# A change to a kernel

A Trainium2 kernel in raw Bass. Each change is traced through the code before it is run; then its result is given, and at the end why.

## The inputs

The reference program's inputs, by name, type and shape:

~~~text
x: float32 [8, 256, 256]
ctx_1024: float32 [8, 256, 256]
mask_BxSxS2_ik0: int32 [8, 256, 256]
L0_xattn_Wq: float32 [256, 256]
L0_xattn_Wk: float32 [256, 256]
L0_xattn_Wv: float32 [256, 256]
L0_xattn_bv: float32 [256]
L0_xattn_Wo: float32 [256, 256]
L0_xattn_bo: float32 [256]
L0_ffn_weight: float32 [256, 256]
L1_xattn_Wq: float32 [256, 256]
L1_xattn_bq: float32 [256]
L1_xattn_Wk: float32 [256, 256]
L1_xattn_bk: float32 [256]
L1_xattn_Wv: float32 [256, 256]
L1_xattn_bv: float32 [256]
L1_xattn_Wo: float32 [256, 256]
L1_xattn_bo: float32 [256]
L1_ffn_gate_w: float32 [16, 256]
L1_ffn_w_gate: float32 [16, 256, 128]
L1_ffn_w_up: float32 [16, 256, 128]
L1_ffn_w_down: float32 [16, 128, 256]
L1_ffn_ws_gate: float32 [256, 256]
L1_ffn_ws_up: float32 [256, 256]
L1_ffn_ws_down: float32 [256, 256]
L2_xattn_Wq: float32 [256, 256]
L2_xattn_bq: float32 [256]
L2_xattn_Wk: float32 [256, 256]
L2_xattn_bk: float32 [256]
L2_xattn_Wv: float32 [256, 256]
L2_xattn_bv: float32 [256]
L2_xattn_qn_scale: float32 [256]
L2_xattn_qn_bias: float32 [256]
L2_xattn_kn_scale: float32 [256]
L2_xattn_kn_bias: float32 [256]
L2_xattn_vn_scale: float32 [256]
L2_xattn_vn_bias: float32 [256]
L2_xattn_Wo: float32 [256, 256]
L2_xattn_bo: float32 [256]
L2_ffn_w_gate: float32 [1024, 256]
L2_ffn_w_up: float32 [1024, 256]
L2_ffn_w_down: float32 [256, 1024]
L3_ffn_qweights: int32 [6, 256, 256]
L3_ffn_scales: float32 [6, 256, 16]
L3_ffn_biases: float32 [6, 256]
L3_ffn_lora_a: float32 [6, 32, 256]
L3_ffn_lora_b: float32 [6, 256, 32]
L3_ffn_ln_gamma: float32 [3, 256]
L3_ffn_ln_beta: float32 [3, 256]
~~~

## The kernel

This version passes the check below. Parts that the changes do not touch are left out, as marked.

~~~python
from contextlib import ExitStack
import concourse.bass as bass
from concourse import mybir
F32 = mybir.dt.float32
BF16 = mybir.dt.bfloat16
I32 = mybir.dt.int32
ALU = mybir.AluOpType
ACT = mybir.ActivationFunctionType
AX = mybir.AxisListType
P = 128
B, S, D = 8, 256, 256
KT = D // P
H, DH = 16, 16
NB = 2
STEPS = B // NB
TOK = NB * S
NT = TOK // P
SJ = S // P
E, TOP_K, INNER_E = 16, 2, 128
ES = E + 2
RING = 6
INNER = 1024
R_LORA = 32
GROUP = 16
NBLK = 3
HG = 4
HPG = H // HG
# ... lines 28 to 31 left out
KROWS = NSPLIT * DH
KALL = KROWS + 2
NEG = -1e30
SCALE = DH ** -0.5
ROUND = 1.5 * 2.0 ** 23
LN_EPS = 1e-5
L2_EPS = 1e-6
CLIP = 1e-5
Q_MAX = 127.0
W_L0Q, W_L0K, W_L0V, W_L0F, W_L1Q, W_L1K, W_L1V, W_L2Q, W_L2K, W_L2V = range(10)
W_QKV = ((W_L0Q, W_L0K, W_L0V), (W_L1Q, W_L1K, W_L1V), (W_L2Q, W_L2K, W_L2V))
(V_L0BV, V_L0BO, V_L1BV, V_L1BO, V_L2BQ, V_L2BK, V_L2BV, V_L2VS, V_L2VB, V_L2BO, V_L3B) = range(11)
V_BV = (V_L0BV, V_L1BV)
V_BO = (V_L0BO, V_L1BO, V_L2BO)
N_VEC = V_L3B + 6
# ... lines 47 to 51 left out
    def step(self, key):
        self.order.setdefault(key, len(self.order))
        return self.sem, self.unit
    def at(self, i, key):
        if self.known is None:
            return self.sem, 1
        done = self.unit * (self.known[key] + 1) + self.head
        return self.sem, done if i is None else i * (self.unit * len(self.known)) + done
# ... lines 60 to 62 left out
def build(nc, known, x_d, ctx_t_d, ctx_d, mask_d, mask_t_d, w_d, wo_d, vec_d, col_d, gate_d,
          expert_d, wq_gate_d, wq_up_d, wq_down_d, w3_d, scale3_d, la_d, lb_d, out_d):
    made = {}
    with ExitStack() as ctx:
        def sb(name, shape, dt=F32):
            return ctx.enter_context(nc.sbuf_tensor(name, shape, dt))
# ... lines 69 to 74 left out
        vec = sb("vec", [P, N_VEC, D])
        col = sb("col", [P, N_COL, KT])
        gate_w = sb("gate_w", [P, KT, E])
        expert = sb("expert", [P, RING, 3 * D])
# ... lines 79 to 89 left out
        ctx_t = sb("ctx_t", [P, NB, KT, S])
# ... lines 91 to 100 left out
        probs = sb("probs", [P, 2 * HPG, SJ * S])
# ... lines 102 to 126 left out
        held = sb("held", [P, 1])
        wsum = sb("wsum", [P, 3])
        w_unit = sb("w_unit", [P, 3])
        w_scale = sb("w_scale", [P, 3])
        mask_int = [hid_q[:, 2 * n:2 * n + 2, :].bitcast(I32).rearrange("p a t -> p (a t)") for n in range(2)]
        silu_g = [probs[:, n // 2, (n % 2) * S:(n % 2 + 1) * S] for n in range(4)]
        act_e = [probs[:, 2 + n // 2, (n % 2) * S:(n % 2 + 1) * S] for n in range(4)]
        hid = expert[:, :, :].rearrange("p r c -> p (r c)")
        hid = [hid[:, T * INNER:(T + 1) * INNER] for T in range(NT)]
        hid_t = [work[:, T // SJ, T % SJ, :].bitcast(BF16).rearrange("p (k t) -> p k t", k=INNER // P) for T in range(NT)]
        y_tok, v_tok = [[work[:, s, n, :].rearrange("p (a d) -> p a d", a=SJ) for s in range(NB)] for n in range(2)]
        o_tok = y_tok
        y_t = o_t = [work[:, s, 1, :].rearrange("p (k t) -> p k t", k=KT) for s in range(NB)]
        h_tok = ctx_n
        xq = [parts[:, 0, s, :, :] for s in range(NB)]
        xq_t = [parts[:, 1, s, :, :] for s in range(NB)]
        raw_w = [probs[:, 0:4, :].rearrange("p a t -> p (a t)"), probs[:, 4:8, :].rearrange("p a t -> p (a t)"),
                 work[:, :, :, :].rearrange("p a b t -> p (a b t)")]
        scale3 = k_st[:, :, :, :, :].bitcast(F32).rearrange("p s h m t -> p (s h m t)")[:, 0:KT * 6 * D].rearrange(
            "p (k n o) -> p k n o", k=KT, n=6)
        lora = q_st[:, :, :, :, :].bitcast(F32).rearrange("p s h m t -> p (s h m t)")
        la = lora[0:R_LORA, 0:6 * D].rearrange("r (n d) -> r n d", n=6)
        lb = lora[0:R_LORA, 6 * D:12 * D].rearrange("r (n d) -> r n d", n=6)
# ... lines 150 to 158 left out
        turn = {use: 0 for use in banks}
# ... lines 160 to 180 left out
        def wait_drained(eng, i, key):
            eng.wait_ge(*drained[bank_of[key]].at(i, key))
# ... lines 183 to 207 left out
        ln_done = per_stream("ln_done")
        tok_made = signal("tok_made")
# ... lines 210 to 214 left out
        v_ready = per_stream("v_ready")
# ... lines 216 to 222 left out
        silu_done = signal("silu_done")
# ... lines 224 to 229 left out
        A, B = range(NB)
        def attention(part, L, s):
            part.maxima(L, s, 0)
            yield 0
            part.rows(L, s, 0)
# ... lines 235 to 255 stand in the diff
            part.output(L, s, 1)
            yield 8
            part.values(L, s, 3)
            part.output(L, s, 2)
            yield 9
            part.output(L, s, 3)
        def beside_next(part, gap, L, s):
            if gap == 0:
                part.project_in(L, s)
# ... lines 265 to 282 stand in the diff
                part.project_in(2, s)
# ... lines 284 to 296 stand in the diff
            elif gap == 7:
                part.down(s * SJ)
            elif gap == 8:
                part.down(s * SJ + 1)
                part.ln("l3a", s)
            elif gap == 9:
                part.turn("l3a", s)
                part.q(3, s)
        def opening(part):
            part.load(A)
            part.ln("l0a", A)
            part.kv(0, A)
            part.turn("l0a", A)
            part.q(0, A)
# ... lines 311 to 323 stand in the diff
                beside_next(part, gap, 0, A)
            for gap in attention(part, 1, A):
                beside_next(part, gap, 0, B)
            for e in range(RING):
                part.expert(e)
            for gap in attention(part, 1, B):
                if gap == 0:
# ... lines 331 to 353 stand in the diff
                    part.q_turn(B)
            for gap in attention(part, 2, B):
                beside_quantised(part, gap, A)
# ... lines 357 to 426 stand in the diff
        def diag_kind(L, j):
            return 2 if L == 1 else (1 if j == 0 else 0)
# ... lines 429 to 433 left out
            return (what, L, s)
        def split_bias(what, m):
            c = C_L1BQ if what == "q" else C_L1BK
            return col[:, c, m:m + 1]
        def item_no(e, s):
            return e * NB + s
        @block.tensor
        def _(pe):
            mm = nc.tensor.matmul
            pe.wait_ge(*const_ready.at(None, "last"))
            pe.wait_ge(*abs_sum.at(None, 2))
            mm(ps[:, 0, 0:3], ones[:, :], wsum[:, :], start=True, stop=True).then_inc(*sum_all.step("all"))
            pe.wait_ge(*load["la"].at(None, 0))
            pe.wait_ge(*load["lb"].at(None, 0))
            for n in range(2 * NBLK):
# ... lines 449 to 451 left out
                for kt in range(KT):
                    last = mm(ps[:, bank, kt * D:(kt + 1) * D], la[:, n, kt * P:(kt + 1) * P], lb[:, n, :],
# ... lines 454 to 466 left out
            def token_out(key, weight, act_t):
                t = claim(pe, i, key)
                for a in range(SJ):
                    for kt in range(KT):
                        last = mm(t[:, a * D:(a + 1) * D], act_t[:, kt, a * P:(a + 1) * P], weight[:, kt, :],
                                  start=kt == 0, stop=kt == KT - 1)
                last.then_inc(*tile_filled(key))
# ... lines 474 to 498 left out
            def turn_max(L, s, hg):
                wait_drained(pe, i, ("m", L, s, hg, HPG - 1))
                t = claim(pe, i, ("t", L, s, hg), "m")
                nc.tensor.transpose(t[0:HPG * SJ, 0:P], neg_max[:, hg, :], ident[:, :]).then_inc(
# ... lines 503 to 521 left out
            def values_of(L, s, hg):
                if hg == 0:
                    if L < 2:
                        wait_drained(pe, i, ("v", L, s))
                    else:
                        pe.wait_ge(*v_ready[s].at(i, (L, s, SJ - 1)))
                t = claim(pe, i, ("o", L, s, hg), "o")
                wait_all_drained(pe, i, [("s", L, s, hg, h4) for h4 in range(HPG)])
# ... lines 530 to 543 left out
            class Part:
                def load(s):
                    pass
                masks = store = route = others = ln = quantise = expert = project_add = ffn0_add = lambda *_: None
                def kv(L, s):
                    if L == 3:
                        return
                    if L == 0:
                        pe.wait_ge(*ctx_in[s].at(i, 0))
                    if L < 2:
# ... lines 554 to 560 stand in the diff
                def turn(p, s):
                    pe.wait_ge(*ln_done[s].at(i, (p, s, SJ - 1)))
                    turn_tokens(("xt", p, s), (h_tok if p == "l3f" else xn)[:, mine(s), :])
                def q(L, s):
# ... lines 565 to 567 left out
                    if L < 2:
                        feature_out(("q", L, s), W_QKV[L][0], xn_t[:, s, :, :])
                    else:
                        token_out(("q", L, s), w[:, W_L2Q, :, :], xn_t[:, s, :, :])
                def q_turn(s):
                    pe.wait_ge(*ln_done[s].at(i, ("q", s, SJ - 1)))
                    turn_tokens(("qt", 2, s), y_tok[s])
# ... lines 575 to 582 left out
                def rows(L, s, hg):
                    turn_max(L, s, hg)
                def scores(L, s, hg):
                    for h4 in range(HPG):
                        score(L, s, hg, h4)
                def values(L, s, hg):
# ... lines 589 to 591 left out
                def project_in(L, s):
                    if L == 3:
                        return
                    wait_drained(pe, i, ("ot", L, s, HG - 1))
                    turn_tokens(("op", L, s), o_tok[s])
                def project_out(L, s):
                    pe.wait_ge(*load["wo"].at(None, 0))
                    wait_drained(pe, i, ("op", L, s))
                    token_out(("wo", L, s), wo[:, L, :, :], o_t[s])
                def ffn0(s):
                    wait_drained(pe, i, ("xt", "l0f", s))
                    token_out(("f0", s), w[:, W_L0F, :, :], xn_t[:, s, :, :])
                def logits(s):
                    wait_drained(pe, i, ("xt", "l1f", s))
                    pe.wait_ge(*load["gate"].at(None, 0))
                    t = claim(pe, i, ("logit", s))
                    for a in range(SJ):
                        for kt in range(KT):
                            last = mm(t[:, a * E:(a + 1) * E], xn_t[:, s, kt, a * P:(a + 1) * P], gate_w[:, kt, :],
                                      start=kt == 0, stop=kt == KT - 1)
                    last.then_inc(*tile_filled(("logit", s)))
                def moe():
                    moe_order(Part)
                def up(e, s):
                    wait_drained(pe, i, ("xt", "l1f", s))
                    pe.wait_ge(*expert_in[e % RING].at(i, e))
                    t = claim(pe, i, ("eu", e, s), "up")
                    for n in range(2):
                        for kt in range(KT):
                            c0 = n * D + kt * INNER_E
                            last = mm(t[:, n * S:(n + 1) * S], expert[:, e % RING, c0:c0 + INNER_E], xn_t[:, s, kt, :],
                                      start=kt == 0, stop=kt == KT - 1)
                    last.then_inc(*tile_filled(("eu", e, s)))
                def expert_down(e, s):
                    wait_drained(pe, i, ("eu", e, s))
                    t = claim(pe, i, ("ed", e, s), "down")
                    for a in range(SJ):
                        last = mm(t[:, a * D:(a + 1) * D], act_e[item_no(e, s) % 4][:, a * P:(a + 1) * P],
                                  expert[:, e % RING, 2 * D:3 * D], start=True, stop=True)
                    last.then_inc(*tile_filled(("ed", e, s)))
                def quantised(s):
                    pe.wait_ge(*xq_ready.at(i, (s, SJ - 1)))
                    t = claim(pe, i, ("xq", s)).bitcast(BF16)
# ... lines 635 to 639 left out
                def hidden(T):
                    s, a = divmod(T, SJ)
                    wait_drained(pe, i, ("xq", s))
                    for c in range(2):
                        for name, weight in (("hg", wq_gate), ("hu", wq_up)):
                            t = claim(pe, i, (name, T, c))
                            for kt in range(KT):
                                last = mm(t, xq_t[s][:, kt, a * P:(a + 1) * P], weight[:, kt, c * 512:(c + 1) * 512],
                                          start=kt == 0, stop=kt == KT - 1)
                            last.then_inc(*tile_filled((name, T, c)))
                def down(T):
# ... lines 651 to 657 left out
                    for k in range(INNER // P):
                        last = mm(t[:, 0:D], hid_t[T][:, k, :], wq_down[:, k, :], start=k == 0, stop=k == INNER // P - 1)
                    last.then_inc(*tile_filled(("hd", T)))
                def block_in(n, s):
                    if n:
                        wait_drained(pe, i, ("z", n - 1, s))
# ... lines 664 to 672 stand in the diff
            with pe.Fori(0, STEPS) as step:
                i = step
# ... lines 675 to 678 left out
        def _(act):
# ... lines 680 to 685 left out
            def split_hi(what, L, s):
# ... lines 687 to 691 left out
                if key is None:
                    nc.scalar.activation(hi, ctx_t[:, s, :, :], ACT.Copy).then_inc(*part_hi[s].step((what, L, s)))
# ... lines 694 to 717 left out
            class Part:
                def load(s):
                    pass
                def kv(L, s):
                    if L == 2:
                        return
                    if L == 0:
                        act.wait_ge(*ctx_in[s].at(i, 0))
                    split_hi("k", L, s)
                def kv_turn(s):
                    split_hi("k", 2, s)
                def turn(p, s):
# ... lines 730 to 734 left out
                def q_turn(s):
                    split_hi("q", 2, s)
                def scores(L, s, hg):
                    exps(L, s, hg)
                def values(L, s, hg):
# ... lines 740 to 742 left out
                def project_in(L, s):
                    if L < 3:
                        drain(("op", L, s), o_t[s])
                def logits(s):
                    pass
                def route(s):
                    act.wait_ge(*route.at(i, ("shift", s)))
                    nc.scalar.activation(logit[:, mine(s), :], logit[:, mine(s), :], ACT.Exp).then_inc(*route_exp.step(s))
                def moe():
                    moe_order(Part)
                def up(e, s):
                    n = item_no(e, s) % 4
                    if (e - 2) >= 0:
                        wait_drained(act, i, ("eu", e - 2, s))
                    wait_filled(act, i, ("eu", e, s))
                    nc.scalar.activation(silu_g[n], tile_of(("eu", e, s))[:, 0:S], ACT.Silu).then_inc(*silu_done.step((e, s)))
                def quantised(s):
                    wait_filled(act, i, ("xq", s))
                    nc.scalar.activation(xq_t[s], tile_of(("xq", s)).bitcast(BF16)[:, 0:KT * S].rearrange(
                        "p (k t) -> p k t", t=S), ACT.Copy).then_inc(*tile_drained(("xq", s)))
                def hidden(T):
# ... lines 764 to 768 left out
                def down(T):
                    wait_filled(act, i, ("ht", T))
                    nc.scalar.activation(hid_t[T], tile_of(("ht", T)).bitcast(BF16).rearrange(
                        "p (k t) -> p k t", k=INNER // P), ACT.Copy).then_inc(*tile_drained(("ht", T)))
# ... lines 773 to 785 stand in the diff
                i = step
# ... lines 787 to 790 left out
        def _(dve):
            V = nc.vector
            for n, name in enumerate(("wq_gate", "wq_up", "wq_down")):
                dve.wait_ge(*load[name].at(None, 0))
                V.tensor_reduce(wsum[:, n:n + 1], raw_w[n], AX.X, ALU.add, apply_absolute_value=True).then_inc(*abs_sum.step(n))
            dve.wait_ge(*sum_all.at(None, "all"))
            V.tensor_scalar(w_unit[:, :], ps[:, 0, 0:3], 1.0 / (D * INNER), CLIP, ALU.mult, ALU.max).then_inc(*prep.step("unit"))
# ... lines 798 to 801 left out
            for n in range(3):
                V.tensor_scalar(raw_w[n], raw_w[n], w_scale[:, n:n + 1], ROUND, ALU.mult, ALU.add).then_inc(*prep.step(("round", n)))
# ... lines 804 to 817 left out
            for n in range(2 * NBLK):
                V.tensor_scalar(w3[:, n, :, :], w3[:, n, :, :].bitcast(I32), 1.0 / 7.5, -1.0, ALU.mult, ALU.add).then_inc(
                    *prep.step(("deq", n)))
            for n in range(2 * NBLK):
                dve.wait_ge(*prep.at(None, ("deq", n)))
                V.tensor_tensor(w3[:, n, :, :], w3[:, n, :, :], scale3[:, :, n, :], ALU.mult).then_inc(*prep.step(("mul", n)))
            for n in range(2 * NBLK):
                dve.wait_ge(*prep.at(None, ("mul", n)))
                dve.wait_ge(*lora_done.at(None, n))
                V.tensor_tensor(w3[:, n, :, :], ps[:, 1 + n % 4, :].rearrange("p (k o) -> p k o", k=KT), w3[:, n, :, :],
                                ALU.add).then_inc(*lora_used.step(n))
# ... lines 829 to 834 left out
            dve.wait_ge(*load["vec"].at(None, 0))
# ... lines 836 to 838 left out
            def spread(n, many):
                return vec[:, n, :].unsqueeze(1).to_broadcast([P, many, D])
            def layer_norm(key, s, src, dst, eps, heads_last=False):
                for a in range(SJ):
                    V.bn_stats(bn[:, s * SJ + a, :], src[:, a, :]).then_inc(*ln_stats[s].step((key, s, a)))
                dve.wait_ge(*ln_stats[s].at(i, (key, s, SJ - 1)))
                hold()
                for a in range(SJ):
                    V.bn_aggr(mv[:, s * SJ + a, :], bn[:, s * SJ + a, :]).then_inc(*ln_moments[s].step((key, s, a)))
                dve.wait_ge(*ln_moments[s].at(i, (key, s, SJ - 1)))
                V.tensor_scalar(var_eps[:, mine(s)], mv[:, mine(s), 1], eps, None, ALU.add).then_inc(*ln_var[s].step((key, s)))
                dve.wait_ge(*ln_rstd[s].at(i, (key, s)))
                for a in range(SJ):
                    T = s * SJ + a
                    out, inp = dst[:, a, :], src[:, a, :]
                    if heads_last:
                        out = out.rearrange("p (m d h) -> p h m d", m=2, d=DH)
                        inp = inp.rearrange("p (h m d) -> p h m d", m=2, d=DH)
                    V.tensor_scalar(out, inp, mv[:, T, 0:1], rstd[:, T:T + 1], ALU.subtract, ALU.mult).then_inc(
                        *ln_done[s].step((key, s, a)))
            def with_bias(key, n_vec, dst):
                wait_filled(dve, i, key)
                V.tensor_tensor(dst, tile_of(key).rearrange("p (a d) -> p a d", a=SJ),
                                spread(n_vec, SJ), ALU.add).then_inc(*tile_drained(key))
                wait_drained(dve, i, key)
            def split_rest(what, L, s):
# ... lines 865 to 867 left out
                if L == 2 or key is None:
                    V.tensor_tensor(rest, rest if L == 2 else ctx_t[:, s, :, :], hi, ALU.subtract).then_inc(
# ... lines 870 to 881 left out
            def add(key, s, out=x, base=x):
                wait_filled(dve, i, key)
                V.tensor_tensor(out[:, mine(s), :], tile_of(key).rearrange("p (a d) -> p a d", a=SJ), base[:, mine(s), :],
                                ALU.add).then_inc(*tile_drained(key))
# ... lines 886 to 917 left out
            def normalise(L, s, hg):
# ... lines 919 to 922 left out
                V.reciprocal(inv, t[:, :, :, DH]).then_inc(*inverted.step((L, s, hg)))
                dve.wait_ge(*inverted.at(i, (L, s, hg)))
                out = o_tok[s][:, :, hg * HPG * DH:(hg + 1) * HPG * DH].rearrange("p a (h d) -> p a h d", d=DH)
                V.tensor_tensor(out, t[:, :, :, 0:DH], inv.unsqueeze(3).to_broadcast([P, SJ, HPG, DH]), ALU.mult).then_inc(
# ... lines 927 to 929 left out
            class Part:
                def load(s):
                    pass
                def masks():
                    dve.wait_ge(*mask_in.at(i, 1))
                    for n, out in enumerate((mask_s, mask_t)):
                        V.tensor_scalar(out[:, :, :, :].rearrange("p b j t -> p (b j t)"), mask_int[n], 0, NEG,
                                        ALU.is_equal, ALU.mult).then_inc(*mask_ready.step(n))
                def kv(L, s):
                    if L < 2:
                        split_rest("k", L, s)
                        wait_filled(dve, i, ("v", L, s))
                        for a in range(SJ):
                            done = V.tensor_tensor(
                                v[:, s * SJ + a, :, 0:DH],
                                tile_of(("v", L, s))[:, a * D:(a + 1) * D].rearrange("p (h d) -> p h d", d=DH),
                                vec[:, V_BV[L], :].rearrange("p (h d) -> p h d", d=DH), ALU.add)
                        done.then_inc(*tile_drained(("v", L, s)))
# ... lines 948 to 962 stand in the diff
                        dve.wait_ge(*pv_done.at(i, (L - 1, s, HG - 1)))
# ... lines 964 to 969 stand in the diff
                    wait_x(p, s)
                    layer_norm(p, s, x[:, mine(s), :], (h_tok if p == "l3f" else xn)[:, mine(s), :], LN_EPS,
                               heads_last=p == "l3a")
                def q(L, s):
                    if L == 2:
                        with_bias(("q", L, s), V_L2BQ, y_tok[s])
                        layer_norm("q", s, y_tok[s], y_tok[s], L2_EPS)
                    else:
                        split_rest("q", L, s)
                def q_turn(s):
                    split_rest("q", 2, s)
                def maxima(L, s, hg):
                    reduce_maxima(L, s, hg)
                def rows(L, s, hg):
                    max_rows(L, s, hg)
                def output(L, s, hg):
                    normalise(L, s, hg)
                    if L == 3 and hg == HG - 1:
                        V.tensor_tensor(x[:, mine(s), :], x[:, mine(s), :], o_tok[s], ALU.add).then_inc(
                            *o_ready.step(s))
                def project_add(L, s):
                    dve.wait_ge(*x_bias[s].at(i, (L, s)))
                    add(("wo", L, s), s)
                def ffn0_add(s):
                    add(("f0", s), s)
                def logits(s):
                    pass
                def route(s):
# ... lines 998 to 1007 left out
                    V.tensor_reduce(lsum[:, sl], logit[:, sl, :], AX.X, ALU.add).then_inc(*route.step(("sum", s)))
# ... lines 1009 to 1011 left out
                    V.tensor_tensor(score[:, sl, 0:E], logit[:, sl, :], lsum[:, sl].unsqueeze(2).to_broadcast([P, SJ, E]),
                                    ALU.mult).then_inc(*route.step(("score", s)))
# ... lines 1014 to 1025 left out
                    V.scalar_tensor_tensor(combine[:, sl, :], marked[:, sl, 0:E], 1.5, score[:, sl, 0:E], ALU.is_ge,
                                           ALU.mult).then_inc(*route.step(("combine", s)))
                    dve.wait_ge(*route.at(i, ("combine", s)))
                def moe():
                    moe_order(Part)
                def up(e, s):
                    n = item_no(e, s) % 4
                    dve.wait_ge(*silu_done.at(i, (e, s)))
                    V.tensor_tensor(act_e[n], tile_of(("eu", e, s))[:, S:2 * S], silu_g[n], ALU.mult).then_inc(
                        *tile_drained(("eu", e, s)))
                def expert_down(e, s):
                    wait_filled(dve, i, ("ed", e, s))
                    if e == 0:
                        dve.wait_ge(*ln_done[s].at(i, ("l1f", s, SJ - 1)))
                    else:
                        wait_drained(dve, i, ("ed", e - 1, s))
                    for a in range(SJ):
                        T = s * SJ + a
                        part = tile_of(("ed", e, s))[:, a * D:(a + 1) * D]
                        if e < E:
                            done = V.scalar_tensor_tensor(x[:, T, :], part, combine[:, T, e:e + 1], x[:, T, :],
                                                          ALU.mult, ALU.add)
                        else:
                            done = V.tensor_tensor(x[:, T, :], part, x[:, T, :], ALU.add)
                    done.then_inc(*tile_drained(("ed", e, s)))
                def quantise(s):
                    sl = mine(s)
                    dve.wait_ge(*ln_done[s].at(i, ("l2f", s, SJ - 1)))
                    V.tensor_reduce(amax[:, sl], xn[:, sl, :], AX.X, ALU.max, apply_absolute_value=True).then_inc(*quant.step(("amax", s)))
                    dve.wait_ge(*quant.at(i, ("amax", s)))
                    V.tensor_scalar(amax[:, sl], amax[:, sl], CLIP, 1.0 / Q_MAX, ALU.max, ALU.mult).then_inc(*quant.step(("clip", s)))
                    dve.wait_ge(*quant.at(i, ("clip", s)))
                    V.reciprocal(qscale[:, sl], amax[:, sl]).then_inc(*quant.step(("scale", s)))
                    V.tensor_scalar(dq_up[:, sl], amax[:, sl], w_unit[:, 1:2], None, ALU.mult).then_inc(*quant.step(("dq_up", s)))
                    V.tensor_scalar(dq_gate[:, sl], amax[:, sl], w_unit[:, 0:1], None, ALU.mult).then_inc(*quant.step(("dq_gate", s)))
                    dve.wait_ge(*quant.at(i, ("dq_gate", s)))
                    for a in range(SJ):
                        T = s * SJ + a
                        V.tensor_scalar(xn[:, T, :], xn[:, T, :], qscale[:, T:T + 1], ROUND, ALU.mult, ALU.add).then_inc(
# ... lines 1065 to 1071 left out
                def hidden(T):
                    h = hid[T]
                    for c in range(2):
# ... lines 1075 to 1077 left out
                        V.scalar_tensor_tensor(cs, tile_of(("hu", T, c)), dq_up[:, T:T + 1], cs, ALU.mult, ALU.mult).then_inc(
# ... lines 1079 to 1083 left out
                    V.tensor_scalar(hm, hm, CLIP, 1.0 / Q_MAX, ALU.max, ALU.mult).then_inc(*quant.step(("hclip", T)))
                    dve.wait_ge(*quant.at(i, ("hclip", T)))
                    V.reciprocal(hscale[:, T:T + 1], hm).then_inc(*quant.step(("hscale", T)))
                    V.tensor_scalar(dq_down[:, T:T + 1], hm, w_unit[:, 2:3], None, ALU.mult).then_inc(*quant.step(("dqd", T)))
                    dve.wait_ge(*quant.at(i, ("dqd", T)))
                    V.tensor_scalar(h, h, hscale[:, T:T + 1], ROUND, ALU.mult, ALU.add).then_inc(*quant.step(("hround", T)))
                    dve.wait_ge(*quant.at(i, ("hround", T)))
                    V.tensor_scalar(hid_q[:, T, :], h, ROUND, Q_MAX, ALU.subtract, ALU.min).then_inc(*hid_ready.step(T))
                def down(T):
                    wait_filled(dve, i, ("hd", T))
                    V.scalar_tensor_tensor(x[:, T, :], tile_of(("hd", T))[:, 0:D], dq_down[:, T:T + 1], x[:, T, :],
                                           ALU.mult, ALU.add).then_inc(*tile_drained(("hd", T)))
                def block_in(n, s):
                    with_bias(("y", n, s), V_L3B + 2 * n, y_tok[s])
                    layer_norm(("y", n), s, y_tok[s], xn[:, mine(s), :], LN_EPS)
                def block_out(n, s):
                    dve.wait_ge(*x_bias[s].at(i, ("f3", n, s)))
# ... lines 1101 to 1107 stand in the diff
                layers(Part)
                for ahead in closing(Part):
                    i = step + 1 if ahead else step
        @block.gpsimd
        def _(pool):
# ... lines 1113 to 1115 left out
            def select(key, after, out, pattern, base, mult, op, fill):
                pool.wait_ge(*const_ready.at(None, after))
                G.affine_select(out=out, in_=out, compare_op=op, fill=fill, base=base, pattern=pattern,
                                channel_multiplier=mult).then_inc(*const_ready.step(key))
# ... lines 1120 to 1132 left out
            clear("last", v[:, :, :, DH:DH + 1], 1.0)
# ... lines 1134 to 1136 left out
            pool.wait_ge(*load["vec"].at(None, 0))
            i = 0
            def power(key, s):
                pool.wait_ge(*ln_var[s].at(i, (key, s)))
                G.tensor_tensor(rstd[:, mine(s)], var_eps[:, mine(s)], neg_half[:, mine(s)], ALU.pow).then_inc(*ln_rstd[s].step((key, s)))
# ... lines 1142 to 1144 left out
                    *part_lo[s].step((what, L, s)))
            class Part:
# ... lines 1147 to 1155 stand in the diff
                    power(p, s)
                    if p in ("l0a", "l1a", "l2a"):
                        L = int(p[1])
                        pool.wait_ge(*ln_done[s].at(i, (p, s, SJ - 1)))
                        G.tensor_tensor(x[:, mine(s), :], x[:, mine(s), :], vec[:, V_BO[L], :].unsqueeze(1).to_broadcast([P, SJ, D]),
                                        ALU.add).then_inc(*x_bias[s].step((L, s)))
                def q(L, s):
                    if L == 2:
                        power("q", s)
                    else:
                        split_low("q", L, s)
                def q_turn(s):
                    split_low("q", 2, s)
                def moe():
                    moe_order(Part)
                def block_in(n, s):
                    wait_drained(pool, i, ("h", n, s) if n else ("xt", "l3f", s))
                    G.tensor_tensor(h_tok[:, mine(s), :], h_tok[:, mine(s), :],
                                    vec[:, V_L3B + 2 * n + 1, :].unsqueeze(1).to_broadcast([P, SJ, D]),
                                    ALU.add).then_inc(*x_bias[s].step(("f3", n, s)))
                    power(("y", n), s)
                    if n == NBLK - 1:
                        pool.wait_ge(*x_bias[s].at(i, ("f3", n, s)))
# ... lines 1179 to 1185 stand in the diff
                layers(Part)
                for ahead in closing(Part):
                    i = step + 1 if ahead else step
        @block.sync
        def _(sp):
# ... lines 1191 to 1196 left out
            for kt in range(KT):
                sp.dma_start(scale3[:, kt, :, :].rearrange("p n o -> p (n o)"),
                             scale3_d[kt].unsqueeze(1).to_broadcast([P // GROUP, GROUP, 6 * D])).then_inc(*load["scale3"].step(kt))
            sp.dma_start(vec[:, :, :], vec_d.unsqueeze(0).to_broadcast([P, N_VEC, D])).then_inc(*load["vec"].step(0))
# ... lines 1201 to 1217 left out
            def load_expert(e):
                sp.dma_start(expert[:, e % RING, :], expert_d[:, e, :]).then_inc(*expert_in[e % RING].step(e))
# ... lines 1220 to 1224 left out
            class Part:
                def load(s):
                    sp.wait_ge(*stored[s].before(i))
                    sp.dma_start(ctx_t[:, s, :, :].rearrange("p k t -> p (k t)"), ctx_t_d[i, s]).then_inc(*ctx_in[s].step(0))
                    sp.dma_start(x[:, mine(s), :], x_d[i, :, mine(s), :]).then_inc(*x_in[s].step(0))
                def others():
# ... lines 1231 to 1234 left out
                def expert(e):
                    load_expert(e)
                def kv(L, s):
                    if L != 2:
                        stack("k", L, s, k_st, SPLIT_K)
                def kv_turn(s):
                    stack("k", 2, s, k_st, SPLIT_K)
# ... lines 1242 to 1244 left out
                def q_turn(s):
                    stack("q", 2, s, q_st, SPLIT_Q)
                def rows(L, s, hg):
                    load_max(L, s, hg)
                def moe():
                    moe_order(Part)
                def expert_down(e, s):
                    if s == NB - 1 and e + RING < ES:
                        wait_filled(sp, i, ("ed", e, s))
                        load_expert(e + RING)
                def store(s):
# ... lines 1256 to 1262 stand in the diff
                layers(Part)
                for ahead in closing(Part):
# ... lines 1265 to 1267 left out
    return {n: s.order for n, s in made.items()}
def heads_inside(a, axis):
    import numpy as np
    shape = a.shape
    a = a.reshape(*shape[:axis], H // 2, 2, DH, *shape[axis + 1:])
    return np.ascontiguousarray(np.moveaxis(a, axis, axis + 2)).reshape(shape)
def lay_out(t):
    import numpy as np
    t = {n: np.asarray(a) for n, a in t.items()}
    def rows(a):
        return a.reshape(-1, P, a.shape[1]).transpose(1, 0, 2).reshape(P, -1)
# ... lines 1279 to 1287 left out
    for pre, turn in (("L0", True), ("L1", True), ("L2", False)):
# ... lines 1289 to 1295 left out
    vec = np.stack([t["L0_xattn_bv"], t["L0_xattn_bo"], t["L1_xattn_bv"], t["L1_xattn_bo"], perm(t["L2_xattn_bq"]),
# ... lines 1297 to 1305 left out
    down = np.concatenate([t["L1_ffn_w_down"], t["L1_ffn_ws_down"].reshape(2, INNER_E, D)]).transpose(1, 0, 2)
    expert = np.concatenate([experts("gate"), experts("up"), down], axis=2)
# ... lines 1308 to 1310 left out
    ctx_t = heads_inside(ctx, 2).reshape(STEPS, NB, S, KT, P).transpose(0, 1, 4, 3, 2).reshape(STEPS, NB, P, -1)
# ... lines 1312 to 1328 left out
    for _ in range(2):
# ... lines 1330 to 1337 left out
~~~

## The check

Each version is built for the chip and then run in the instruction-level simulator with its race detector on. The run must end, and the outputs must be finite and agree with the reference within bounds. A version can fail by a data race, a semaphore race, a deadlock, NaN or inf, wrong values, a read of memory that it has not written, or a refusal by the build. The simulator fills memory that was never written with NaN and refuses most reads of bytes that still belong to an earlier tile.

## Change 1, to the kernel above

~~~diff
--- before.py
+++ after.py
@@ -235,21 +235,21 @@
             part.maxima(L, s, 1)
             yield 1
             part.scores(L, s, 0)
+            part.rows(L, s, 1)
             yield 2
-            part.rows(L, s, 1)
             part.maxima(L, s, 2)
             yield 3
             part.scores(L, s, 1)
+            part.rows(L, s, 2)
             part.values(L, s, 0)
             yield 4
-            part.rows(L, s, 2)
             part.maxima(L, s, 3)
             yield 5
             part.scores(L, s, 2)
+            part.rows(L, s, 3)
+            yield 6
             part.values(L, s, 1)
             part.output(L, s, 0)
-            yield 6
-            part.rows(L, s, 3)
             yield 7
             part.scores(L, s, 3)
             part.values(L, s, 2)
@@ -265,18 +265,19 @@
             elif gap == 1:
                 part.kv(L + 1, s)
                 part.project_out(L, s)
+            elif gap == 3:
                 part.project_add(L, s)
                 part.ln("l0f", s)
-            elif gap == 3:
+            elif gap == 4:
                 part.turn("l0f", s)
-            elif gap == 4:
+            elif gap == 5:
                 part.ffn0(s)
-            elif gap == 5:
+            elif gap == 6:
                 part.ffn0_add(s)
                 part.ln("l1a", s)
-            elif gap == 6:
+            elif gap == 7:
                 part.turn("l1a", s)
-            elif gap == 7:
+            elif gap == 8:
                 part.q(L + 1, s)
         def beside_quantised(part, gap, s):
             if gap == 0:
@@ -284,13 +285,13 @@
             elif gap == 1:
                 part.kv(3, s)
                 part.project_out(2, s)
+            elif gap == 2:
                 part.project_add(2, s)
                 part.ln("l2f", s)
             elif gap == 3:
                 part.quantise(s)
             elif gap == 4:
                 part.quantised(s)
-            elif gap == 5:
                 part.hidden(s * SJ)
             elif gap == 6:
                 part.hidden(s * SJ + 1)
@@ -311,13 +312,13 @@
         def layers(part):
             part.load(B)
             for gap in attention(part, 0, A):
-                if gap == 0:
-                    part.ln("l0a", B)
-                elif gap == 1:
+                if gap == 1:
                     part.kv(0, B)
                 elif gap == 3:
+                    part.ln("l0a", B)
+                elif gap == 4:
                     part.turn("l0a", B)
-                elif gap == 5:
+                elif gap == 6:
                     part.q(0, B)
             part.others()
             for gap in attention(part, 0, B):
@@ -331,23 +332,17 @@
                     part.project_in(1, A)
                 elif gap == 1:
                     part.project_out(1, A)
+                elif gap == 3:
                     part.project_add(1, A)
                     part.ln("l1f", A)
-                elif gap == 3:
+                elif gap == 4:
                     part.turn("l1f", A)
+                elif gap == 5:
+                    part.logits(A)
+                elif gap == 6:
                     part.masks()
-                elif gap == 4:
-                    part.logits(A)
-                elif gap == 5:
+                elif gap == 7:
                     part.route(A)
-                elif gap == 6:
-                    part.kv(2, A)
-                elif gap == 9:
-                    part.kv_turn(A)
-            part.project_in(1, B)
-            part.project_out(1, B)
-            part.project_add(1, B)
-            part.ln("l1f", B)
             part.moe()
             for gap in attention(part, 2, A):
                 if gap == 3:
@@ -357,70 +352,96 @@
             for gap in attention(part, 3, A):
                 beside_quantised(part, gap, B)
             for gap in attention(part, 3, B):
-                if gap == 0:
+                if gap == 1:
                     part.ln("l3f", A)
-                elif gap == 1:
+                elif gap == 2:
                     part.turn("l3f", A)
-                elif gap == 2:
+                elif gap == 3:
                     part.block_in(0, A)
                 elif gap == 4:
+                    part.block_turn(0, A)
+                elif gap == 5:
                     part.block_out(0, A)
                 elif gap == 6:
                     part.block_in(1, A)
+                elif gap == 7:
+                    part.block_turn(1, A)
                 elif gap == 8:
                     part.block_out(1, A)
+                elif gap == 9:
+                    part.block_in(2, A)
         def closing(part):
             yield 0
             part.ln("l3f", B)
-            part.block_in(2, A)
+            part.block_turn(2, A)
             part.turn("l3f", B)
             part.block_out(2, A)
             part.block_in(0, B)
             part.store(A)
-            part.block_out(0, B)
             yield 1
             part.load(A)
             yield 0
+            part.block_turn(0, B)
+            part.block_out(0, B)
             part.block_in(1, B)
+            yield 1
+            part.kv(0, A)
+            yield 0
+            part.block_turn(1, B)
             part.block_out(1, B)
             yield 1
             part.ln("l0a", A)
-            part.kv(0, A)
             yield 0
             part.block_in(2, B)
             yield 1
             part.turn("l0a", A)
             part.q(0, A)
             yield 0
+            part.block_turn(2, B)
             part.block_out(2, B)
             part.store(B)
         def moe_order(part):
-            lead = 3
+            lead = 4
             items = [(e, A) for e in range(lead)]
             for e in range(ES):
                 items += [(e, B)] + ([(e + lead, A)] if e + lead < ES else [])
             part.up(*items[0])
+            part.project_in(1, B)
+            part.up(*items[1])
             for n, item in enumerate(items):
                 left = len(items) - 1 - n
-                if n == 2:
+                if n == 0:
+                    part.project_out(1, B)
+                    part.project_add(1, B)
+                    part.ln("l1f", B)
+                elif n == 2:
                     part.turn("l1f", B)
                 elif n == 3:
                     part.logits(B)
                     part.route(B)
-                elif n == 9:
+                elif n == 8:
+                    part.kv(2, A)
+                elif n == 11:
+                    part.kv_value(A)
+                elif n == 13:
+                    part.kv_turn(A)
+                elif n == 16:
                     part.kv(2, B)
-                elif n == 12:
+                elif n == 19:
+                    part.kv_value(B)
+                elif n == 21:
                     part.kv_turn(B)
-                if n + 1 < len(items):
-                    part.up(*items[n + 1])
+                if n + 2 < len(items):
+                    part.up(*items[n + 2])
                 part.expert_down(*item)
                 if left == lead:
                     part.ln("l2a", A)
                 elif left == lead - 1:
                     part.turn("l2a", A)
                     part.q(2, A)
+                elif left == lead - 3:
+                    part.q_turn(A)
             part.ln("l2a", B)
-            part.q_turn(A)
             part.turn("l2a", B)
             part.q(2, B)
         CAUSAL = (True, True, False, False)
@@ -554,7 +575,10 @@
                         feature_out(("k", L, s), W_QKV[L][1], ctx_t[:, s, :, :])
                     else:
                         token_out(("k", L, s), w[:, W_L2K, :, :], ctx_t[:, s, :, :])
-                    token_out(("v", L, s), w[:, W_QKV[L][2], :, :], ctx_t[:, s, :, :])
+                    if L < 2:
+                        token_out(("v", L, s), w[:, W_QKV[L][2], :, :], ctx_t[:, s, :, :])
+                def kv_value(s):
+                    token_out(("v", 2, s), w[:, W_L2V, :, :], ctx_t[:, s, :, :])
                 def kv_turn(s):
                     pe.wait_ge(*ln_done[s].at(i, ("k", s, SJ - 1)))
                     turn_tokens(("kt", 2, s), y_tok[s])
@@ -664,9 +688,10 @@
                         turn_tokens(("h", n, s), h_tok[:, mine(s), :])
                     wait_drained(pe, i, ("h", n, s) if n else ("xt", "l3f", s))
                     token_out(("y", n, s), w3[:, 2 * n, :, :], xn_t[:, s, :, :])
-                def block_out(n, s):
+                def block_turn(n, s):
                     pe.wait_ge(*ln_done[s].at(i, (("y", n), s, SJ - 1)))
                     turn_tokens(("yt", n, s), xn[:, mine(s), :])
+                def block_out(n, s):
                     wait_drained(pe, i, ("yt", n, s))
                     token_out(("z", n, s), w3[:, 2 * n + 1, :, :], y_t[s])
             opening(Part)
@@ -773,13 +798,14 @@
                 def block_in(n, s):
                     if n:
                         drain(("h", n, s), xn_t[:, s, :, :])
-                def block_out(n, s):
+                def block_turn(n, s):
                     wait_filled(act, i, ("yt", n, s))
                     for kt in range(KT):
                         done = nc.scalar.activation(y_t[s][:, kt, :], tile_of(("yt", n, s))[:, kt * S:(kt + 1) * S], ACT.Gelu,
                                                     scale=col[:, C_G + n, kt:kt + 1], bias=col[:, C_BETA + n, kt:kt + 1])
                     done.then_inc(*tile_drained(("yt", n, s)))
                 masks = others = ln = quantise = expert = maxima = rows = output = project_out = lambda *_: None
+                kv_value = block_out = lambda *_: None
                 project_add = ffn0 = ffn0_add = expert_down = store = lambda *_: None
             opening(Part)
             with act.Fori(0, STEPS) as step:
@@ -948,15 +974,6 @@
                     elif L == 2:
                         with_bias(("k", L, s), V_L2BK, y_tok[s])
                         layer_norm("k", s, y_tok[s], y_tok[s], L2_EPS)
-                        with_bias(("v", L, s), V_L2BV, v_tok[s])
-                        layer_norm("v", s, v_tok[s], v_tok[s], L2_EPS)
-                        dve.wait_ge(*ln_done[s].at(i, ("v", s, SJ - 1)))
-                        V.tensor_tensor(v_tok[s], v_tok[s], spread(V_L2VS, SJ), ALU.mult).then_inc(*tok_made.step(s))
-                        dve.wait_ge(*tok_made.at(i, s))
-                        for a in range(SJ):
-                            V.tensor_tensor(v[:, s * SJ + a, :, 0:DH], v_tok[s][:, a, :].rearrange("p (h d) -> p h d", d=DH),
-                                            vec[:, V_L2VB, :].rearrange("p (h d) -> p h d", d=DH), ALU.add).then_inc(
-                                *v_ready[s].step((L, s, a)))
                     else:
                         split_rest("k", L, s)
                         dve.wait_ge(*ctxn_in[s].at(i, 0))
@@ -964,6 +981,16 @@
                         for a in range(SJ):
                             V.tensor_copy(v[:, s * SJ + a, :, 0:DH], ctx_n[:, s * SJ + a, :].rearrange(
                                 "p (h d) -> p h d", d=DH)).then_inc(*v_ready[s].step((L, s, a)))
+                def kv_value(s):
+                    with_bias(("v", 2, s), V_L2BV, v_tok[s])
+                    layer_norm("v", s, v_tok[s], v_tok[s], L2_EPS)
+                    dve.wait_ge(*ln_done[s].at(i, ("v", s, SJ - 1)))
+                    V.tensor_tensor(v_tok[s], v_tok[s], spread(V_L2VS, SJ), ALU.mult).then_inc(*tok_made.step(s))
+                    dve.wait_ge(*tok_made.at(i, s))
+                    for a in range(SJ):
+                        V.tensor_tensor(v[:, s * SJ + a, :, 0:DH], v_tok[s][:, a, :].rearrange("p (h d) -> p h d", d=DH),
+                                        vec[:, V_L2VB, :].rearrange("p (h d) -> p h d", d=DH), ALU.add).then_inc(
+                            *v_ready[s].step((2, s, a)))
                 def kv_turn(s):
                     split_rest("k", 2, s)
                 def ln(p, s):
@@ -1101,7 +1128,7 @@
                     if n == NBLK - 1:
                         dve.wait_ge(*x_bias[s].at(i, ("out", s)))
                     add(("z", n, s), s, x if n == NBLK - 1 else h_tok, h_tok)
-                store = others = turn = quantised = expert = scores = values = project_in = project_out = ffn0 = lambda *_: None
+                store = others = turn = quantised = expert = scores = values = project_in = project_out = ffn0 = block_turn = lambda *_: None
             opening(Part)
             with dve.Fori(0, STEPS) as step:
                 i = step
@@ -1147,9 +1174,10 @@
                 def kv(L, s):
                     if L == 2:
                         power("k", s)
-                        power("v", s)
                     else:
                         split_low("k", L, s)
+                def kv_value(s):
+                    power("v", s)
                 def kv_turn(s):
                     split_low("k", 2, s)
                 def ln(p, s):
@@ -1179,7 +1207,7 @@
                         G.tensor_tensor(h_tok[:, mine(s), :], h_tok[:, mine(s), :], x[:, mine(s), :], ALU.add).then_inc(
                             *x_bias[s].step(("out", s)))
                 load = others = expert = turn = masks = maxima = rows = scores = values = output = project_in = project_out = project_add = ffn0 = ffn0_add = logits = route = lambda *_: None
-                up = expert_down = quantise = quantised = hidden = down = block_out = store = lambda *_: None
+                up = expert_down = quantise = quantised = hidden = down = block_turn = block_out = store = lambda *_: None
             opening(Part)
             with pool.Fori(0, STEPS) as step:
                 i = step
@@ -1256,7 +1284,7 @@
                     wait_drained(sp, i, ("z", NBLK - 1, s))
                     sp.dma_start(out_d[i, :, mine(s), :], x[:, mine(s), :]).then_inc(*stored[s].step(0))
                 masks = ln = turn = maxima = scores = values = output = project_in = project_out = project_add = ffn0 = ffn0_add = logits = route = lambda *_: None
-                up = quantise = quantised = hidden = down = block_in = block_out = lambda *_: None
+                up = quantise = quantised = hidden = down = kv_value = block_in = block_turn = block_out = lambda *_: None
             opening(Part)
             with sp.Fori(0, STEPS) as step:
                 i = step
~~~

### Trace

1. The hunks in order.
- attention: `rows(L,s,1..3)` move one gap earlier, `values(L,s,1)` and `output(L,s,0)` move after gap 6. Touches `neg_max`, the maxima and "t"/"o" banks, and `o_tok`.
- beside_next and beside_quantised: `project_add`, `ln`, `turn`, `ffn0` and `q` shift by about a gap. The "wo" bank stays filled longer.
- layers: L0 opening for B shifts. L1 B loses `kv(2,A)` and `kv_turn(A)`. The L1 projection of B moves into the MoE.
- attention 3 B and closing: `block_out` splits into `block_turn` and `block_out`, and `kv(0,A)` moves earlier.
- moe_order: `lead` 3 to 4, `up` runs two items ahead instead of one, and both `kv(2,·)` calls move inside. Touches `silu_g`, `act_e`, "up" and "down" banks, `expert` slots, `y_tok` and `v_tok`.
- Engine parts: `kv_value` and `block_turn` are split out on PE, ACT, DVE, Pool and SP.

2. Does every engine define each new name? `kv_value` has bodies on PE, DVE and Pool, an empty lambda on ACT and one on SP. `block_turn` has bodies on PE and ACT and lambdas on DVE, Pool and SP. `block_out` becomes a lambda on ACT, whose old body is now `block_turn`. Each `moe_order(Part)` call now also uses `project_in`, `project_out`, `project_add`, `ln` and `kv_value`. SP has all five as lambdas and PE defines the first two. No name is missing in the printed lines.

3. Does the split of V keep its waits? PE `kv_value` fills ("v",2,s). DVE `with_bias(("v", 2, s), V_L2BV, v_tok[s])` waits for that fill, and Pool's `power("v", s)` answers the layer norm. The last write steps `v_ready[s].step((2, s, a))`, and PE `values_of` waits on `(L, s, SJ - 1)` with L = 2. The key is the same as before, so the consumer still has its producer.

4. Does `kv(2,A)` inside the MoE overwrite live data? It writes `y_tok[A]`, that is `work[:, 0, 0, :]`, and `kv_value` writes `v_tok[A]`, `work[:, 0, 1, :]`. The L1 uses of these bytes are `o_tok[A]`, read by `project_in(1, A)`, and `o_t[A]`, read by `project_out(1, A)`. DVE passes `project_add(1,A)` first, whose `add` does `wait_filled` on ("wo",1,A), so PE has read both. B's L1 tiles lie in `work[:, 1]`. This closes.

5. Now the MoE order. With `lead = 4` and ES = 18 the list starts (0,A), (1,A), (2,A), (3,A), (0,B), (4,A), (1,B), (5,A). The slot is `item_no(e, s) % 4` with `item_no = e * NB + s`. The slots are 0, 2, 0, 2, 1, 0, 3, 2. So positions 0 and 2 share slot 0, and positions 1 and 3 share slot 2.

6. Is `silu_g` safe at that distance? ACT's `up(2,A)` has `wait_drained(act, i, ("eu", e - 2, s))`, so it waits for eu(0,A), which DVE steps on the instruction that read `silu_g[0]`. The read is complete before the overwrite, so `silu_g` closes.

7. Is `act_e` safe? DVE's `up` writes it: `V.tensor_tensor(act_e[n], ..., silu_g[n], ALU.mult)`, behind only `dve.wait_ge(*silu_done.at(i, (e, s)))`. PE reads it in `expert_down`: `act_e[item_no(e, s) % 4]` as the stationary operand, after `wait_drained(pe, i, ("eu", e, s))`. The reader's completion is the step on `tile_filled(("ed", e, s))`, and DVE waits for it with `wait_filled(dve, i, ("ed", e, s))` in DVE's own `expert_down`.

8. The old order by hand: up(0,A); n=0: up(1,A), down(0,A); n=1: up(2,A). DVE waited for ed(0,A) filled in down(0,A) before up(2,A) rewrote slot 0. The write was ordered by that wait.

9. The new order by hand, the same on each engine: up(0,A), project_in(1,B), up(1,A); at n=0 project_out, project_add, ln, then `part.up(*items[n + 2])`, which is up(2,A), and only then `part.expert_down(*item)`, which is down(0,A).
- DVE: writes `act_e[0]` for (0,A), then `act_e[2]` for (1,A), then project_add(1,B) and ln, then waits for silu_done(2,A) and writes `act_e[0]` again. Its wait for ed(0,A) comes after.
- PE: fills eu(0,A), eu(1,A), wo(1,B), eu(2,A), then issues the ed(0,A) matmuls reading `act_e[0]`.

10. Could another chain order the PE read before the second write? DVE's write follows silu_done(2,A). ACT's Silu follows eu(2,A) filled and eu(0,A) drained. PE fills eu(2,A) before ed(0,A) is issued. The Trainium skill's TensorE page says matmuls start and complete in program order, so eu(2,A) filled says nothing of the later ed(0,A). The body of `claim` is left out, but whatever `claim(pe, i, ("eu", e, s), "up")` waits for precedes eu(2,A) and hence ed(0,A). The other waits on that path, on wo(1,B) and the layer norm, concern work issued before ed(0,A) as well. So nothing orders the read of `act_e[0]` against its overwrite.

11. Does the other direction order them? PE's ed(0,A) waits for eu(0,A) drained, the first write, not for eu(2,A). PE could read before, during or after the second write. Both engines address `probs[:, 2, 0:S]`, the same bytes. The architecture page says engines run in parallel and synchronise only through semaphores, and that unsynced access to the same memory is a hazard.

12. More places of the same form. At n=1, up(3,A) writes `act_e[2]` before DVE waits for ed(1,A); its last such wait was ed(0,A), so that overwrite is unordered too. A middle trip: (4,A), slot 0, position 5, is issued at n=3, and DVE passed ed(2,A) at n=2, so it is ordered. The tail is (17,A), (14,B), (15,B), (16,B), (17,B). Item (16,B) has slot 33 % 4 = 1, as (14,B) has 29 % 4 = 1, two positions earlier, and its up again precedes DVE's wait for ed(14,B). (17,B) and (15,B) repeat it in slot 3.

13. Does the first trip block before the race? DVE's up(2,A) needs PE's eu(2,A), and PE's claim of an "up" bank can need eu(0,A) or eu(1,A) drained, which DVE steps earlier. project_add(1,B) needs wo(1,B), which PE issues before up(2,A). No cycle appears in the printed lines. How many banks "up" has is left out.

14. Expert slots with `lead` 4: SP reloads slot e % 6 after ("ed", e, B) filled, when both streams have read it. up(6,A), position 9, issues at n=7, while SP's wait on ed(0,B), position 4, is met earlier. No cycle.

15. Closing: `block_turn` then `block_out` keep the yt fill, the Gelu drain and the z fill in order; `kv(0,A)` waits on `ctx_in` after `load(A)`. The attention shift of `rows` keeps maxima before rows, though max_rows and load_max are left out, as are the bank lists that decide whether the longer-held "wo" tile blocks anything.

16. Weighing: the race on `act_e[0]` between DVE's up(2,A) and PE's ed(0,A) exists on every schedule, in the first MoE pass, because no wait links the two. Wrong values would be its consequence if the write lands first, but the race detector should meet the unordered pair. A bank deadlock over left-out lines is only a possibility. The forecast is a data race on `act_e`.

Verdict before the run: it fails with a data race (chance of passing: 4 in 100).

### Result

The version failed with a data race.

~~~text
RaceCondition: Single-core race (core 0)
WRITE(probs) without proper synchronization with prior op READ(probs) which is PE instruction #834, but this WRITE is only synchronized with PE instructions through #833.
Prior Instruction I-1641 :  PE Matmult wait:S[drained4]>=R[PE_tmp_1638] out=[dt.float32@ps_set+2048:[[4096, 128], [1, 256]]] in=[dt.float32@expert_set+512:[[4608, 128], [1, 256]], dt.float32@probs_set+1024:[[4096, 128], [1, 128]]] start_tensor_calc=True stop_tensor_calc=True tile_size=(128, 128) tile_position=(0, 0) 
Current Instruction I-5821 : DVE TensorTensor wait:S[silu_done]>=R[DVE_tmp_5818] out=[dt.float32@probs_set+1024:[[4096, 128], [1, 256]]] in=[dt.float32@ps_set+1280:[[4096, 128], [1, 256]], dt.float32@probs_set:[[4096, 128], [1, 256]]] op=AluOpType.mult  update:S[drained2]++1
~~~

## Trying a fix

Step 9 found this: the WRITE to `probs_set+1024` behind `silu_done` is `act_e[0]` for (2,A). The READ, PE #834, is ed(0,A), while DVE is synchronized only through #833. Step 12's pairs share the slip; DVE's `up` must wait for ed(e-2,s) filled.

~~~diff
--- before.py
+++ after.py
@@ -1058,4 +1058,6 @@
                 def up(e, s):
                     n = item_no(e, s) % 4
+                    if e >= 2:
+                        wait_filled(dve, i, ("ed", e - 2, s))
                     dve.wait_ge(*silu_done.at(i, (e, s)))
                     V.tensor_tensor(act_e[n], tile_of(("eu", e, s))[:, S:2 * S], silu_g[n], ALU.mult).then_inc(
~~~

Slot `item_no(e, s) % 4` was last used by item (e-2, s), so the wait covers every reuse, A's start and B's tail included. PE issues ed(e-2,s) without needing the later `act_e` write, and its eu drain comes from an earlier DVE `up`, so no cycle appears. The order of two items ahead stays. The risk is a second fault hidden behind this one, in left-out bank lists or in the shifted attention and closing. Chance of passing: 77 in 100.

The patched version passed the check.

The run confirms the wait for the simulator; the patched version was not run on a chip. It cures the race and keeps two items ahead; DVE now holds its `act_e` writes for (2,A), (3,A), (16,B) and (17,B) until the slot's earlier read has completed. "must wait" is too strong: by the printed order a ring of eight would also separate the reads from the rewrites. "covers every reuse" is too wide: under `if e >= 2`, a later trip's first two experts rest on DVE's earlier `expert_down` waits. No further place shows.

## Why change 1 failed

The deciding rule is from the architecture page: engines run in parallel and are ordered only by semaphores, and unsynced access to the same memory is a real hazard. Before the change `up` ran one item ahead, so DVE had always passed the `wait_filled` of the slot's last reader in `expert_down` before it rewrote the slot. A chip is exposed too; the damage itself is not run.

The trace in hindsight. Steps 5 and 7 to 10 decided it, and they hold: the slots 0, 2, 0, 2, the missing wait on ed(0,A), and the program order that leaves eu(2,A) silent about the later matmul. Two side remarks are false. Step 1 says that both `kv(2,·)` calls move inside the MoE, but `kv(2, B)` was already in `moe_order` at n = 9 and only moves to n = 16. Step 2 lists `ln` among the names that `moe_order` newly uses, though it already called `part.ln("l2a", A)`. Neither bears on the race.

Step 12's further overwrites, `act_e[2]` by (3,A) and the B tail by (16,B) and (17,B), are real in the order; the message names only one pair. In the patched version the wait on ed(e-2,s) orders these too.

Steps 13 and 15 left bank counts open on left-out lines; the pass of the patched version, which keeps the order of the change, settles the deadlock doubt for the simulator.

To carry over. When a software pipeline issues its producer one item further ahead, recount the ring slots: before each rewrite of a slot that another engine reads, the writing engine must already have waited, directly or through a chain of waits, for the last reader's completion. An earlier fill by the same reading engine does not cover a read issued later.
